# A change to a kernel

A Trainium2 kernel in raw Bass. Each change is traced through the code before it is run; then its result is given, and at the end why.

## The inputs

The reference program's inputs, by name, type and shape:

~~~text
x: float32 [16, 256, 2048]
ctx_4096: float32 [16, 256, 2048]
L0_ffn_W: float32 [2048, 2048]
L0_ffn_b: float32 [2048]
L0_ffn_A: float32 [64, 2048]
L0_ffn_B: float32 [2048, 64]
L0_ffn_gate_w: float32 [4, 2048]
L0_ffn_gate_b: float32 [4]
L1_xattn_conv_w: float32 [1, 2, 7]
L1_xattn_bn_gamma: float32 [1]
L1_xattn_bn_beta: float32 [1]
L1_ffn_router_weight: float32 [64, 2048]
L1_ffn_router_bias: float32 [64]
L1_ffn_expert_bias: float32 [64, 2048]
~~~

## The kernel

This version passes the check below. Parts that the changes do not touch are left out, as marked.

~~~python
import math
import numpy as np
import concourse.bass as bass
from concourse import mybir
from concourse.alu_op_type import AluOpType as ALU
from contextlib import ExitStack
FP32 = mybir.dt.float32
FP16 = mybir.dt.float16
BF16 = mybir.dt.bfloat16
UINT8 = mybir.dt.uint8
ACT = mybir.ActivationFunctionType
AX = mybir.AxisListType
# ... lines 13 to 40 left out
def counted(eng, n):
    return n if isinstance(n, int) else eng.snap(eng.to_reg(n))
def attention_phase(nc, x, ctx, xT, dft, x1, x1_squares, wT, w_rows, w_split, w_sums, w_cols, ctx_pairs, x_first, c_first, ident, vl, v_twice, last_squares, x_in2, c_in2, sums_out):
    NB, L, D = x.shape
    TT = L // P
    CW = 512
# ... lines 47 to 61 left out
    pb = lambda name, shape: stack.enter_context(nc.psum_tensor(name, shape, FP32))
# ... lines 63 to 66 left out
    with stack:
# ... lines 68 to 70 left out
        not_slot0 = sb("not_slot0", [P, 1])
# ... lines 72 to 78 left out
        kf = [sb(f"kf{i}", [P, 3, CW]) for i in range(2)]
        vf = [sb(f"vf{i}", [P, 3, CW]) for i in range(2)]
        pq, pe_, po_ = (sb(n, [P, 4, CW]) for n in ("prod_q", "prod_e", "prod_o"))
# ... lines 82 to 103 left out
        bx, by, bz, bu = (pb(n, [P, 2, 512]) for n in ("bx", "by", "bz", "bu"))
# ... lines 105 to 115 left out
        k_part, k_sb, v_sb, c_sb, wb_sb, fold_ok, e_sb = map(sem, (
            "k_part", "k_sb", "v_sb", "c_sb", "wb_sb", "w_folded", "e_sb"))
        p_mul, p_sum, top_a, top_cut, top_b, nmax_ok, w_cut, w_rec, ze_mul, ze_sum, zo_mul, zo_sum, odd_sb, apart_ok, joined_ok, x1_sum = map(sem, (
            "p_mul", "p_sum", "top_a", "top_cut", "top_b", "nmax_ok", "w_cut", "w_rec", "ze_mul", "ze_sum", "zo_mul", "zo_sum", "odd_sb", "apart_ok", "joined_ok", "x1_sum"))
# ... lines 120 to 144 left out
        def _(sp):
# ... lines 146 to 168 left out
            def step(it, k):
# ... lines 170 to 194 left out
                if h is not None:
                    kk = k - AFTER_I
                    s, c, bb = kk % 2, kk % CH, kk // CH
                    pair = counted(sp, it + bb // 2)
                    sp.wait_ge(x1_sum, CT * (h + 1))
                    sp.dma_start(x1[bass.ds(pair, 1), :, c * CT:(c + 1) * CT, bb % 2 * L:(bb % 2 + 1) * L].rearrange("a p j t -> p (a j) t"), xo[s][:]).then_inc(x1_out[s], 16)
# ... lines 201 to 218 left out
        def _(pool):
            pool.memset(not_slot0[:], 1.0).then_inc(const_set, 1)
            pool.memset(eps[:], EPS).then_inc(const_set, 1)
            pool.wait_ge(const_set, 2)
            pool.memset(not_slot0[0:1, :], 0.0).then_inc(const_set, 1)
            def add(out, products, added):
                v = products[:].rearrange("p (c w) n -> p c w n", w=2)
# ... lines 226 to 271 left out
            def spectrum_sum(it, k):
# ... lines 273 to 277 left out
                for a in range(2):
                    pool.wait_ge(p_mul, 2 * h + a + 1)
                    pool.tensor_tensor(pf[(k - AFTER_F) % 2][:, a, :], pq[:, 2 * a, :], pq[:, 2 * a + 1, :], ALU.add).then_inc(p_sum, 1)
# ... lines 281 to 323 left out
        def _(pe):
# ... lines 325 to 329 left out
            def step(it, k):
# ... lines 331 to 333 left out
                if f is not None:
# ... lines 335 to 338 left out
                    folded(bx, m_e, xe[kk % 2], q_mm)
# ... lines 340 to 342 left out
                    elif f == 1:
                        pe.wait_ge(k_sb, 1)
                    folded(by, m_e, ce[kk % 2], k_mm)
# ... lines 346 to 348 left out
                    elif f == 1:
# ... lines 350 to 362 left out
                if t is not None:
# ... lines 364 to 369 left out
                    for a in range(TT):
                        for j in range(CT):
                            mm = pe.transpose(by[:, a, j * P:(j + 1) * P], wk[s][:, j, a * P:(a + 1) * P], ident[:])
                    mm.then_inc(t_mm, 1)
                if f is not None:
                    s = (k - AFTER_F) % 2
                    pe.wait_ge(p_sum, 2 * f + 2)
                    pe.wait_ge(p_mul, 2 * (f + 1))
                    for j in range(CT):
                        for a in range(TT):
                            mm = pe.matmul(bx[:, j // 2, (j % 2) * L:(j % 2 + 1) * L], pf[s][:, a, j * P:(j + 1) * P], m_ic[:, a, :], start=a == 0, stop=a == TT - 1)
                        if j % 2:
                            mm.then_inc(c_mm, 1)
                if t is not None:
                    pe.wait_ge(fold_ok, 2 * (t + 1))
                    folded(by, m_e, we, we_mm)
# ... lines 386 to 392 left out
        def _(act):
            act.wait_ge(const_set, 3)
            def normalize(it, k):
# ... lines 396 to 401 left out
                for a in range(TT):
                    tile = xn[(kk // CH) % 2][:, a, c * CW:(c + 1) * CW]
                    act.activation(tile, tile, ACT.Identity, bias=nmr[:, a:a + 1], scale=rstd[:, a:a + 1]).then_inc(x_normed, 1)
            def split_step(it, k):
# ... lines 406 to 410 left out
                act.activation(w[:], w[:], ACT.Copy, scale=W_SCALE, accum_out=wcol[:, h:h + 1] if isinstance(h, int) else wcol[:, bass.ds(h, 1)]).then_inc(w_scaled, 1)
# ... lines 412 to 414 left out
                act.activation(wp[(k - 1) % 2][:, :, 0, :], w[:].rearrange("p (j n) -> p j n", n=P), ACT.Copy).then_inc(w_hi, 1)
            def last_rows(it, k):
# ... lines 417 to 425 left out
                act.activation(vl2[s][:], vl[s][:], ACT.Copy, scale=2.0).then_inc(vl2_ok, 1)
            def mean(it, k, a):
# ... lines 428 to 435 left out
                act.activation(xn[slot][:, a, :], xn[slot][:, a, :], ACT.Copy, accum_out=total[:, a:a + 1]).then_inc(ln_sum, 1)
                if a == TT - 1:
# ... lines 438 to 440 left out
                    act.activation(negative[:], total[:], ACT.Copy, scale=-1.0 / D).then_inc(ln_mean, 1)
# ... lines 442 to 454 left out
            def correlations(f, half):
# ... lines 456 to 458 left out
                act.activation(co[f % 2][:, 2 * half:2 * half + 2, :].rearrange("p j t -> p (j t)"), bx[:, half, :], ACT.Copy).then_inc(c_sb, 1)
            def step(it, k):
                f = chunk(it, k, AFTER_F)
                g = chunk(it, k, AFTER_I)
                t = chunk(it, k, AFTER_T)
                normalize(it, k)
                last_rows(it, k)
                split_step(it, k)
                mean(it, k, 1)
                squares(it, k, 1)
                if f is not None:
                    s = (k - AFTER_F) % 2
                    act.wait_ge(k_mm, f + 1)
# ... lines 472 to 479 stand in the diff
                    s = (k - AFTER_F) % 2
                    act.wait_ge(v_mm, f + 1)
                    if least(f, 2):
                        act.wait_ge(zo_mul, 2 * (f - 1))
                    act.activation(vf[s][:, 0:2, :], bz[:], ACT.Copy)
                    act.activation(vf[s][:, 2, :], bz[:, 0, :], ACT.Copy, scale=-1.0).then_inc(v_sb, 1)
                if t is not None:
                    s = (k - AFTER_T) % 2
                    act.wait_ge(top_b, CT * (t + 1))
                    act.activation(nmax[s][:], top[s][:, :, 0], ACT.Copy, scale=-1.0).then_inc(nmax_ok, 1)
# ... lines 490 to 496 left out
                if g is not None:
# ... lines 498 to 503 left out
                    act.activation(xo[s][:, :, 0:P - 1], bu[:].rearrange("p b (h t) -> p (b h) t", h=2)[:, :, 0:P - 1], ACT.Copy).then_inc(odd_sb, 1)
# ... lines 505 to 507 left out
                if h is not None:
                    w = wn[(k - 1) % 2]
                    act.wait_ge(wn_in[(k - 1) % 2], 16 * (h // 2 + 1))
                    act.activation(w[:], w[:], ACT.Copy, scale=W_SCALE, accum_out=wrow[:, h:h + 1]).then_inc(w_summed, 1)
                if t is not None:
# ... lines 513 to 515 left out
                    act.activation(wb[:], by[:, 1, :], ACT.Copy).then_inc(wb_sb, 1)
                b = batch(it, k - 3)
                if b is not None:
                    act.wait_ge(ln_mv, b + 1)
                    act.activation(std[:], var[:], ACT.Sqrt, bias=eps[:], scale=1.0 / D).then_inc(ln_std, 1)
# ... lines 521 to 530 left out
        def _(dve):
            dve.wait_ge(consts_in, 16 * N_CONST)
            def products(src, spectrum, out, mul):
                dve.tensor_tensor(out[:, 0:2, :], src, spectrum[:, 0:2, :], ALU.mult).then_inc(mul, 1)
                dve.tensor_tensor(out[:, 2:4, :], src, spectrum[:, 1:3, :], ALU.mult).then_inc(mul, 1)
# ... lines 536 to 559 left out
            def step(it, k):
# ... lines 561 to 563 left out
                if g is not None:
                    dve.wait_ge(wo_mm, g + 1)
                    if least(g, 1):
                        dve.wait_ge(zo_sum, g)
                    products(bz[:], vf[(k - AFTER_I) % 2], po_, zo_mul)
                scales(it, k)
                if t is not None:
                    s = (k - AFTER_T) % 2
                    cut_first(t, (2, 3))
                    for j in range(CT):
                        n_ready = counted(dve, CT * t + j + 1)
                        dve.wait_ge(consts_in, 16 * N_CONST)
                        dve.wait_ge(top_cut, n_ready)
                        dve.max(top[s][:, j, 8:16], wk[s][:, j, :]).then_inc(top_b, 1)
# ... lines 578 to 589 stand in the diff
                        dve.wait_ge(e_sb, CT * t + j - j % 2 + 2)
                        dve.scalar_tensor_tensor(wk[s][:, j, :], co[s][:, j, :], top[s][:, j, TOPK - 1:TOPK], bz[:, j // 2, (j % 2) * L:(j % 2 + 1) * L], ALU.is_ge, ALU.mult, accum_out=wsum[:, j:j + 1]).then_inc(w_cut, 1)
                    dve.wait_ge(w_cut, CT * (t + 1))
                    if least(t, 2):
                        dve.wait_ge(x1_sum, CT * (t - 1))
                    dve.reciprocal(wrec[s][:], wsum[:]).then_inc(w_rec, 1)
                variance(it, k)
                if g is not None:
                    kk = k - AFTER_I
                    s = kk % 2
# ... lines 600 to 614 left out
                if t is not None:
# ... lines 616 to 619 left out
                    dve.tensor_tensor(we[:, 0, :], by[:, 0, :], wb[:], ALU.add).then_inc(fold_ok, 1)
                    dve.tensor_tensor(we[:, 1, :], by[:, 0, :], wb[:], ALU.subtract).then_inc(fold_ok, 1)
# ... lines 622 to 631 left out
                if t is not None:
# ... lines 633 to 636 left out
                    products(by[:], kf[s], pe_, ze_mul)
# ... lines 638 to 640 left out
def ffn_phase(nc, x1, x1_squares, w_split, w_sums, w_cols, loraT, bias, gateT, gate_b, ctxT, ident_d, xn3, rows3, masks, feat, keep, bad, flag, gate_tiles, gate_in, conv_w, gamma, beta, x_first, c_first, x_in_first, c_in, sums_out):
    NPAIR, _, KT, T = x1.shape
    L = T // 2
    D = KT * P
    OT = KT
    R = loraT.shape[0]
    OG = w_split.shape[1]
# ... lines 648 to 657 left out
    GT, GU = 4, 8
# ... lines 659 to 679 left out
    with stack:
# ... lines 681 to 697 left out
        aug_a, aug_b = sb("aug_a", [P, OT * P], FP16), sb("aug_b", [P, OT * P], FP16)
        gh, gl = sb("gh", [P, KT, GC], FP16), sb("gl", [P, KT, GC], FP16)
        gmean = sb("gmean", [P, GC])
        wc = sb("w_cols_in", [P, KT // 2, OT // OG, 2])
        wcs, wsum = sb("w_sums_in", [P, OT, w_sums.shape[1] // OT]), sb("w_sums_col", [P, OT])
# ... lines 703 to 705 left out
        bcol = sb("bcol", [P, OT])
# ... lines 707 to 735 left out
        (k_in, spread_ok, wcs_ok, wsum_mm, cw_ok, gsum_mm, gmean_ok, gc_ok, g_hi, g_lo, bs_ok, bs_mm, bsum_ok, aug_hi, s_hi, aug_ok, id_ok, r_in, k_set, hi_ok, lo_ok, low2_ok, sq_ok, part_ok, sqsum_ok, fold_ok,
         g_mm, gsb_ok, t_mm, tok_ok, var2_ok, std2, rt_ok, rb_mm, r2_ok, sc_ok, low_ok, ready_ok, low_t, arhs_ok, w_used, out_mm, ev_ok, x2_ok,
         st3_mm, std3, r3t_ok, rb3_mm, r3_ok, xn3_ok, cmax_ok, smax_ok, csum_ok, xsum_ok,
         feat_ok, row_out, flag_mm, flag_ok, bn_ok, std_ok, guess_ok, off_ok, sign_ok, fin_ok, cut_ok, top_ok, kth_ok, mask_ok, bad_ok) = map(sem, (
             "k2_in", "w_sums_spread", "w_sums_ok", "w_sums_mm", "w_cols_ok", "gsum_mm", "gmean_ok", "g_centred", "g_hi", "g_lo", "lora_sum_ok", "lora_sum_mm", "lora_sums_ok", "aug_hi", "s_hi", "aug_ok", "ident16_ok", "red2_in", "k2_set", "x_hi", "x_lo", "x_lo2", "sq_ok", "part_ok", "sqsum_ok", "sq_fold",
             "g_mm", "gates_sb_ok", "tokens_mm", "token_ok", "var2_ok", "std2", "rstd2_ok", "r2_mm", "r2_ok", "sc_ok", "low_ok", "arhs_ready", "low_t", "arhs_ok", "w_used", "out_mm", "ev_ok", "x2_ok",
             "st3_mm", "std3", "rstd3_ok", "r3_mm", "r3_ok", "xn3_ok", "cmax_ok", "smax_ok", "csum_ok", "xsum_ok",
             "feat_ok", "row_out", "flag_mm", "flag_ok", "bn_ok", "std_ok", "guess_ok", "off_ok", "sign_ok", "fin_ok", "cut_ok", "top_ok", "kth_ok", "mask_ok", "bad_ok"))
        again = []
        block = stack.enter_context(nc.Block())
        SC_STEPS = 6
        N_IN = 128
        N_SET = 7 + WINDOW
        TOKENS = 15
        NORM3 = {2 + 2 * c: c for c in range(NCH)}
        FEAT = 4
        POOL_LOW = 2
# ... lines 753 to 767 stand in the diff
        is_last = lambda i: isinstance(i, int) and i == NPAIR - 1
        ended = lambda i: isinstance(i, int) and i == NPAIR
        def mask_steps(i, s, u, o):
            if first(i) and o in (1, 4):
                return (i, s, u, BEFORE + o + (o > 1)), (i, s, u, BEFORE + o + (o > 1) + 1)
            if first(i) and o < AHEAD:
                return (i, s, u, BEFORE + o + (o > 1) + (o > 4)),
            if o < KT - AHEAD:
                return (i, s, u, o + AHEAD),
            if not is_last(i) or o < KT - AHEAD + GT:
# ... lines 778 to 782 left out
        def _(sp):
            def load_w(o, c):
                n = (WQ * o + c) % WR
                sp.dma_start(ws[n][:].rearrange("p k a n -> p (k a n)"), w_split[o // OG, o % OG, :, c * CK:(c + 1) * CK, :, :].rearrange("p k a n -> p (k a n)")).then_inc(w_in[n], 16)
# ... lines 787 to 789 left out
            sp.dma_start(wc[:], w_cols.rearrange("p (i c j) -> p i c j", c=OT // OG, j=2)).then_inc(k_in, 16)
            sp.dma_start(wcs[:], w_sums.rearrange("p (o q) -> p o q", o=OT)).then_inc(k_in, 16)
            sp.dma_start(bcol[:], bias).then_inc(k_in, 16)
            sp.dma_start(ident[:], ident_d).then_inc(k_in, 16)
            for h in range(2):
                sp.dma_start(xr[1][h * R:(h + 1) * R, OT // OG:2 * OT // OG, :], loraT.rearrange("r (c n) -> r c n", n=T)).then_inc(k_in, 16)
# ... lines 796 to 799 left out
            def pair(i, s, u):
                for o in range(OT):
                    if o == 8 and not is_last(i):
                        sp.wait_ge(t_mm, i + 1)
                        if isinstance(i, int) and i == NPAIR - 2:
                            sp.wait_ge(sums_out[1], 16 * NPAIR)
                        sp.dma_start(red2[:], x1_squares[bass.ds(i + 1, 1), :, :].rearrange("a p t -> p (a t)")).then_inc(r_in, 16)
                    for c in range(WQ):
                        n = WQ * o + c
                        if n >= WR or not first(i):
                            sp.wait_ge(w_used, WQ * OT * i + n - WR + 1)
                            load_w(o, c)
# ... lines 812 to 819 left out
            pairs(sp, pair, tail)
        @block.gpsimd
        def _(pool):
# ... lines 823 to 864 left out
            def pair(i, s, u):
                for o in range(OT):
                    if o == 12 and not is_last(i):
                        low_part(i + 1, 1 - s)
                    norm3(i, 1 - s, o)
                    for im, _, _, om in mask_steps(i, s, u, o):
                        if (om >= GT or not first(im)) and om % GT >= 2:
                            load_next(im, om)
            pairs(pool, pair, lambda i, s, u: None)
        @block.tensor
        def _(pe):
            def setup():
# ... lines 877 to 882 left out
                pe.wait_ge(spread_ok, OT // OG)
                for c in range(OT // OG):
                    pe.matmul(w_rows[c][:], ones[:], xr[1][:, c, :], start=True, stop=True).then_inc(wsum_mm, 1)
                pe.wait_ge(bs_ok, 3)
                pe.matmul(ps_r[:, 0:R], ones[0:R, :], bsd[:], start=True, stop=True)
                pe.matmul(ps_r[:, R:R + 1], ones[:], bcs[:], start=True, stop=True).then_inc(bs_mm, 1)
            def main(i, o, between={}):
                b = o % RING
                def arrived(c):
                    n = WQ * o + c
                    pe.wait_ge(w_in[n % WR], 16 * (WQ * OT // WR) * i + 16 * (n // WR + 1))
                def product(k, a, x, start):
# ... lines 895 to 900 stand in the diff
                            arrived(k // CK)
                            pe.wait_ge(hi_ok, NCH * i + k // CK + 1)
                        product(k, 0, xh, k == 0)
                        product(k, 1, xh, False)
                    for k in range(KT):
                        c = k // CK
                        if k % CK == 0 and c >= POOL_LOW:
                            pe.wait_ge(low2_ok, (NCH - POOL_LOW) * i + c - POOL_LOW + 1)
                        elif k % CK == 0:
                            pe.wait_ge(lo_ok, POOL_LOW * i + c + 1)
# ... lines 911 to 914 left out
                    for k in range(KT):
                        if k in between:
                            between[k]()
                        if k % CK == 0:
                            arrived(k // CK)
                        for a, x in ((0, xh), (1, xh), (0, xl)):
                            mm = product(k, a, x, k == 0 and a == 0 and x is xh)
                        if k % CK == CK - 1:
                            mm.then_inc(w_used, 1)
            def correct(i, s, o):
# ... lines 925 to 930 stand in the diff
                pe.matmul(acc[o % RING][:], aug_b[:, o * P:(o + 1) * P], ar_b[:], start=False, stop=True).then_inc(out_mm, 1)
# ... lines 932 to 938 stand in the diff
                    for x, g in ((xh, gh), (xh, gl), (xl, gh)):
                        mm = pe.matmul(ps_g[0:GC, :], g[:, k, :], x[:, k, :], start=k == 0 and x is xh and g is gh, stop=k == KT - 1 and x is xl)
                mm.then_inc(g_mm, 1)
            def tokens(i):
                n_gates, n_used = counted(pe, i + 1), counted(pe, i)
                pe.wait_ge(r_in, 16 * (i + 1))
                pe.wait_ge(k_set, N_SET)
                pe.wait_ge(gsb_ok, n_gates)
                if first(i):
                    pe.wait_ge(gmean_ok, 1)
                else:
                    pe.wait_ge(k_set, N_SET)
                    pe.wait_ge(ready_ok, n_used)
                for q in range(QT):
                    pe.transpose(raw[:, q, :], gsb[:, q * P:(q + 1) * P], ident[0:GC, 0:GC])
                for q in range(QT):
                    mm = pe.matmul(sq2[:, q:q + 1], red2[:, q * P:(q + 1) * P], ones[:, 0:1], start=True, stop=True)
                mm.then_inc(t_mm, 1)
# ... lines 957 to 960 left out
            def corrections(i):
                pe.wait_ge(rt_ok, i + 1)
                if first(i):
                    pe.wait_ge(bsum_ok, 2)
                elif least(i, 2):
                    pe.wait_ge(r3_ok, i - 1)
                rows(rt, rb_mm)
                pe.wait_ge(ready_ok, i + 1)
                if first(i):
                    pe.wait_ge(id_ok, 1)
                for q in range(QT):
                    pe.matmul(ps_g[:, q * P:(q + 1) * P], ta[:, q, :, :].rearrange("p w r -> p (w r)"), ident16[:], start=True, stop=True)
                for q in range(QT):
                    mm = pe.matmul(ps_b[:, q * P:(q + 1) * P], tb[:, q, :], ident16[:], start=True, stop=True)
                mm.then_inc(low_t, 1)
# ... lines 976 to 994 left out
            def pair(i, s, u):
                for o in range(OT):
                    if o == LAG + 1:
                        main(i, o, {5 + 3 * first(i): lambda: corrections(i), 11 + 3 * first(i): lambda: correct(i, s, 0)})
                    elif o == LAG and first(i):
                        main(i, o, {8: lambda: tokens(i)})
                    else:
                        main(i, o)
                    if o == 0 and first(i):
                        setup()
                    if o == first(i):
                        gates(i)
                    if o == 1 and not first(i):
                        tokens(i)
                    for done in range(1 if o == LAG + 1 else o, o + 1 if o > LAG else 0):
                        correct(i, s, done)
                    if o == LAG + 1 and not first(i):
                        stats3(i)
                    if o == LAG + 2 and not first(i):
                        rows3_(i)
# ... lines 1015 to 1020 left out
            pairs(pe, pair, tail)
        @block.scalar
        def _(act):
            lora = xr[1][:, OT // OG:2 * OT // OG, :].rearrange("p c n -> p (c n)")
# ... lines 1025 to 1030 left out
            def high(i, s, n_in):
                for c in range(NCH):
                    k = slice(c * CK, (c + 1) * CK)
                    if not first(i):
                        act.wait_ge(w_used, WQ * OT * i - WQ + c + 1)
                    act.wait_ge(x_in[s][c], n_in)
                    act.activation(xh[:, k, :], xr[s][:, k, :], ACT.Copy).then_inc(hi_ok, 1)
            def gates(i):
# ... lines 1039 to 1041 left out
                act.activation(gsb[:], ps_g[0:GC, :], ACT.Copy, scale=1.0 / W_SCALE).then_inc(gsb_ok, 1)
            def deviation2(i):
                act.wait_ge(var2_ok, i + 1)
                if not first(i):
                    act.wait_ge(ready_ok, i)
                act.activation(std[:], v2[:], ACT.Sqrt, bias=eps[:]).then_inc(std2, 1)
            def corrections(i):
                act.wait_ge(rb_mm, i + 1)
                if not first(i):
                    act.wait_ge(x2_ok, OT * i)
                act.activation(r2[:], ps_r[:], ACT.Copy, scale=1.0 / W_SCALE).then_inc(r2_ok, 1)
                act.wait_ge(low_t, i + 1)
                if not first(i):
                    act.wait_ge(out_mm, OT * i)
                act.activation(ar_a[:], ps_g[:], ACT.Copy).then_inc(arhs_ok, 1)
                act.activation(ar_b[:], ps_b[:], ACT.Copy).then_inc(arhs_ok, 1)
            def deviation3(i):
# ... lines 1059 to 1062 left out
                act.activation(s3[:], ps_r[:, 0:QT], ACT.Sqrt, bias=eps[:], scale=1.0 / D).then_inc(std3, 1)
            def rows_(i):
# ... lines 1065 to 1067 left out
                act.activation(r3[:], ps_r[:], ACT.Copy).then_inc(r3_ok, 1)
            def sums(i, s, o):
                for n in range(4 * o, 4 * o + 4):
# ... lines 1071 to 1075 left out
                    act.activation(unread[:, 0, :], cf[n % 4][:], ACT.Copy, accum_out=fp[:, 1, n % 2, n // 2:n // 2 + 1]).then_inc(csum_ok, 1)
                    act.activation(unread[:, 1, :], xr[s][:, n // 2, (n % 2) * L:(n % 2 + 1) * L], ACT.Copy, accum_out=fp[:, 3, n % 2, n // 2:n // 2 + 1]).then_inc(xsum_ok, 1)
                if o == KT // 2 - 1:
                    act.wait_ge(xsum_ok, UNITS * i)
                    act.wait_ge(smax_ok, UNITS * i)
                    act.activation(feat[:, :, bass.ds(2 * (i - 1), 2), :], fp[:], ACT.Copy).then_inc(feat_ok, 1)
            def count(i, q, n):
# ... lines 1083 to 1092 left out
                if n == COUNTS - 1:
# ... lines 1094 to 1096 left out
                    act.activation(kth[q % 2][:], above[q % 2][:], ACT.Identity, bias=half[:], scale=-0.5).then_inc(fin_ok, 1)
# ... lines 1098 to 1109 left out
            def load_x1(i, s, u, c):
                if first(i):
                    act.wait_ge(wsum_mm, OT // OG)
                    act.wait_ge(aug_hi, 2)
                    act.wait_ge(aug_ok, OT // OG + 1)
# ... lines 1115 to 1128 left out
            def mask_slope(i, o):
# ... lines 1130 to 1133 left out
                act.activation(slope[o // GT % 2][:], st6[:, :, 2], ACT.Sqrt, scale=(0.5 / TOKENS_PER_STD) ** 2 / (SAMPLE // 2)).then_inc(std_ok, 1)
            def mask_first(i, o):
                if o % GT in (1, 2) and not ended(i):
                    count(i, o // GT, 2 * (o % GT) - 1)
            def mask_second(i, o):
                if o % GT < 3 and not ended(i):
                    count(i, o // GT, 2 * (o % GT))
            def step(i, s, u, o):
# ... lines 1142 to 1148 left out
                for im, _, _, om in masked[:1]:
                    mask_first(im, om)
                if not first(i) and FEAT <= o < FEAT + KT // 2:
                    sums(i, 1 - s, o - FEAT)
                for im, _, _, om in masked[:1]:
                    if om % GT == 0 and not ended(im):
                        mask_slope(im, om)
                if o == 14 and not is_last(i):
                    deviation2(i + 1)
                    act.wait_ge(x2_ok, OT * (i + 1))
                    square(square_at(i, NCH - 1), xr[s], NCH - 1)
                for im, _, _, om in masked[:1]:
                    mask_second(im, om)
# ... lines 1162 to 1166 left out
                if o in (4, 8, 12):
                    act.wait_ge(x2_ok, OT * i + o)
                    square(square_at(i, o // CK - 1), xr[s], o // CK - 1)
                if o == 15 and not is_last(i):
                    corrections(i + 1)
                for im, _, _, om in masked[1:]:
                    if om % GT == 0:
                        mask_slope(im, om)
                    mask_first(im, om)
                    mask_second(im, om)
            def pair(i, s, u):
                for o in range(OT):
                    step(i, s, u, o)
            def tail(i, s, u):
                act.wait_ge(part_ok, NCH * NPAIR - 1)
                for k in range(CK):
                    act.wait_ge(x2_ok, OT * NPAIR - CK + k + 1)
# ... lines 1184 to 1187 left out
                for o in range(KT // 2):
# ... lines 1189 to 1191 left out
                    elif o == 0:
# ... lines 1193 to 1195 left out
                    for c in range(NCH):
                        act.wait_ge(x_out[p][c], 16 * (NPAIR // 2))
                    act.wait_ge(m_out[p], 16 * (NPAIR // 2))
                act.wait_ge(row_out, 32 * NPAIR)
            high(0, 0, 16)
            act.wait_ge(k_set, N_SET)
            mask_slope(0, 0)
            mask_second(0, 0)
            act.wait_ge(k_in, N_IN)
            act.wait_ge(gc_ok, 2)
# ... lines 1206 to 1221 stand in the diff
            lora = xr[1][:, OT // OG:2 * OT // OG, :].rearrange("p c n -> p (c n)")
            def setup():
                dve.wait_ge(k_in, N_IN)
                dve.tensor_reduce(g32[:, :, WS].rearrange("p (i j) -> p i j", j=2), wc[:].rearrange("p i c j -> p i j c"), AX.X, ALU.add).then_inc(cw_ok, 1)
                dve.memset(g32[:, :, XS], 0.0).then_inc(id_ok, 1)
                dve.wait_ge(cw_ok, 1)
                dve.wait_ge(id_ok, 1)
                dve.tensor_scalar(g32[:, :, WS], g32[:, :, WS], 1.0 / W_SCALE, None, ALU.mult).then_inc(cw_ok, 1)
                dve.tensor_reduce(bs[:], lora[0:R, :], AX.X, ALU.add).then_inc(bs_ok, 1)
                dve.tensor_reduce(bcs[:], bcol[:], AX.X, ALU.add).then_inc(bs_ok, 1)
# ... lines 1232 to 1236 left out
                for c in range(OT // OG):
                    dve.tensor_tensor(xr[1][:, c, :].rearrange("p (j n) -> p j n", j=OG), ident[:].unsqueeze(1).broadcast_to([P, OG, P]), wsum[:, c * OG:(c + 1) * OG].unsqueeze(2).broadcast_to([P, OG, P]), ALU.mult).then_inc(spread_ok, 1)
            def setup_sums():
# ... lines 1240 to 1246 left out
                for c in range(OT // OG):
# ... lines 1248 to 1252 left out
                    dve.scalar_tensor_tensor(aug_b[SL:SL + 1, n], w_rows[c][SL:SL + 1, :], -1.0, aug_b[SL:SL + 1, n], ALU.mult, ALU.subtract).then_inc(aug_ok, 1)
# ... lines 1254 to 1260 left out
                dve.scalar_tensor_tensor(aug_a[R:P, :], lora[R:P, :], W_SCALE, aug_a[R:P, :], ALU.mult, ALU.subtract).then_inc(aug_ok, 1)
# ... lines 1262 to 1286 left out
            def variance2(i):
                n = TOKENS * i
                dve.wait_ge(t_mm, i + 1)
                if not first(i):
                    dve.wait_ge(tok_ok, n)
                else:
                    dve.wait_ge(bsum_ok, 2)
                dve.tensor_scalar(m2[:], raw[:, :, XS], 1.0 / D, None, ALU.mult).then_inc(tok_ok, 1)
                dve.tensor_scalar(m2b[:], raw[:, :, XS], 1.0 / D, bmean[:, 0:1], ALU.mult, ALU.add).then_inc(tok_ok, 1)
                dve.wait_ge(tok_ok, n + 1)
                dve.tensor_tensor(v2[:], m2[:], m2[:], ALU.mult).then_inc(tok_ok, 1)
                dve.wait_ge(tok_ok, n + 3)
                dve.scalar_tensor_tensor(v2[:], sq2, 1.0 / D, v2[:], ALU.mult, ALU.subtract).then_inc(var2_ok, 1)
            def tokens(i, s):
# ... lines 1301 to 1356 left out
            def first_guess(i, q):
                dve.wait_ge(std_ok, NGRP * i + q + 1)
                dve.scalar_tensor_tensor(guess[q % 2][:], slope[q % 2][:], -2.0 * z * TOKENS_PER_STD, st6[:, :, 1], ALU.mult, ALU.subtract).then_inc(guess_ok, 1)
# ... lines 1360 to 1434 left out
            def features(i, s, n):
                at = UNITS * (i - 1) + n
                n_used, n_now, n_next = counted(dve, at - 2), counted(dve, at + 1), counted(dve, at + 2)
                n_x2 = counted(dve, OT * i + (0 if ended(i) else FEAT + n // 4))
# ... lines 1439 to 1449 left out
                for b in range(2):
                    t = slice(b * L, (b + 1) * L)
                    dve.tensor_tensor_reduce(out=cf[(n + b) % 4][:], in0=mk[s][:, k, t], in1=xr[s][:, k, t], scale=1.0, scalar=NEG, op0=ALU.mult, op1=ALU.max,
                                             accum_out=fp[:, 0, b, k:k + 1]).then_inc(cmax_ok, 1)
                for b in range(2):
# ... lines 1455 to 1457 left out
                    dve.tensor_tensor_reduce(out=sf[b], in0=xr[s][:, k, t], in1=cf[(n + b) % 4][:], scale=1.0, scalar=NEG, op0=ALU.subtract, op1=ALU.max,
# ... lines 1459 to 1465 left out
            def take(i, s, o):
                at = OT * i + o
# ... lines 1468 to 1478 left out
            def mask_first(i, o):
                if o % GT in (1, 2) and not ended(i):
                    move_guess(i, o // GT, 2 * (o % GT) - 1)
            def mask_guess(i, o):
                if o % GT == 0 and not ended(i):
                    first_guess(i, o // GT)
            def mask_second(i, o):
                if o % GT < 2 and not ended(i):
                    move_guess(i, o // GT, 2 * (o % GT))
            def step(i, s, u, o):
# ... lines 1489 to 1491 left out
                for im, sm, um, om in masked[:1]:
                    mask_begin(im, om)
                if o <= 12 or is_last(i):
                    take(i, s, o)
                if o == 14 and not is_last(i):
                    variance2(i + 1)
                for im, sm, um, om in masked[:1]:
                    mask_first(im, om)
                if not is_last(i) and o == 12:
                    low_parts(i + 1, 1 - s)
                for im, sm, um, om in masked[:1]:
                    mask_guess(im, om)
                if o == 12 and not is_last(i):
                    for last in range(13, OT):
                        take(i, s, last)
                for im, sm, um, om in masked[:1]:
                    mask_step(im, sm, um, om)
                if o == 14 and not is_last(i):
                    tokens(i + 1, 1 - s)
                if is_last(i) and o == 12:
                    chunk_sums(i, 2)
                elif o in SUMS3 and not (is_last(i) and o > 12):
                    chunk_sums(i, SUMS3[o])
                for im, sm, um, om in masked[:1]:
                    mask_second(im, om)
                for im, sm, um, om in masked[1:]:
                    mask_begin(im, om)
                    mask_first(im, om)
                    mask_guess(im, om)
                    mask_step(im, sm, um, om)
                    mask_second(im, om)
            def pair(i, s, u):
                for o in range(OT):
                    step(i, s, u, o)
# ... lines 1526 to 1540 left out
                    if h + 2 < KT // 2:
                        last_scale(h + 2)
                    for n in range(4 * h, 4 * h + 4, 2):
                        features(i, 1 - s, n)
            first_low_parts()
            setup()
            moments(0, 0)
            first_guess(0, 0)
            mask_second(0, 0)
            setup_sums()
            for om in (1, 2):
# ... lines 1552 to 1562 stand in the diff
            pairs(dve, pair, tail)
    nc.clear_and_free_semaphores(sems)
    nc.all_engine_barrier()
    return again
def exact_masks_phase(nc, ctx_in_time, xn3, masks, feat, again, keep):
    NPAIR, _, KT, T = ctx_in_time.shape
    L = T // 2
    NEG = -3.0e38
    FULL, REST = keep // 8, keep % 8
    ROUNDS = FULL + (REST > 0)
    TAKES = 2 * (2 * ROUNDS + (REST > 0))
# ... lines 1574 to 1582 left out
    with stack:
# ... lines 1584 to 1596 left out
        def _(sp):
            sp.wait_ge(set_ok, 1)
            with sp.If(again[0] > 0):
                with sp.Fori(0, NPAIR) as i, sp.Fori(0, KT) as n:
# ... lines 1601 to 1611 left out
        def _(dve):
            dve.wait_ge(set_ok, 1)
            with dve.If(again[1] > 0):
                with dve.Fori(0, NPAIR) as i, dve.Fori(0, KT) as n:
# ... lines 1616 to 1662 left out
def gates_and_experts_phase(nc, feat, gate_tiles, gate_in, shift_d, keep, xn3, rows3, masks, att, routerT, router_b, expert_b, tail_rows, out):
    NPAIR, _, KT, T = xn3.shape
# ... lines 1665 to 1680 left out
    pb = lambda name, shape: stack.enter_context(nc.psum_tensor(name, shape, FP32))
    sem = lambda name: stack.enter_context(nc.semaphore(name))
    with stack:
# ... lines 1684 to 1724 left out
        x_in = [[sem(f"x3_in{i}_{c}") for c in range(NCH)] for i in range(2)]
        mk_in, s3_in, m3_in = ([sem(f"{n}{i}") for i in range(2)] for n in ("mk3_in", "s3_in", "m3_in"))
        stored = [sem(f"out_stored{i}") for i in range(NCH)]
        (k_in, k_set, rsum_mm, rsum_ok, g_ok, dev_mm, u_ok, x3_ok, sq_ok, half_ok, sq0_mm, lg_mm, lg_ok, tr_mm, step_ok, var_ok, std_ok, arg_ok, exp_ok, wd_ok,
         wt_mm, wds_ok, ab_mm, a1_ok, prod_ok, bias_mm, out_ok) = map(sem, (
             "k3_in", "k3_set", "rsum_mm", "rsum_ok", "g3_ok", "dev3_mm", "u3_ok", "x3_ok", "sq3_ok", "sq3_half", "sq0_mm", "lg_mm", "lg_ok", "tr_mm", "step_ok", "var4_ok", "std4_ok", "arg_ok", "exp_ok", "wd_ok",
             "wt3_mm", "wds_ok", "ab_mm", "a1_ok", "prod_ok", "bias_mm", "out_ok"))
        (shift_in, fy_ok, y_mm, y_ok, halo_mm, halo_ok, tap_ok, sum_ok, mu_mm, mu_ok, cen_ok, zsq_ok, zvar_mm, zstd_ok,
         rs_ok, sc_ok, bn_ok, sig_ok, back_mm, a2_ok, att_ok) = map(sem, (
             "shift_in", "fy_ok", "y_mm", "y_ok", "halo_mm", "halo_ok", "tap_ok", "z_sum_ok", "mu_mm", "mu_ok", "cen_ok", "zsq_ok", "zvar_mm", "zstd_ok",
# ... lines 1735 to 1749 stand in the diff
        @block.sync
        def _(sp):
            def load_masks(i, s):
                sp.dma_start(mk[s][:], masks[bass.ds(i, 1), :, :, :].rearrange("a p k t -> p (a k) t")).then_inc(mk_in[s], 16)
                sp.dma_start(s3[s][:], rows3[1:2, bass.ds(i, 1), :].rearrange("r a t -> r (a t)")).then_inc(s3_in[s], 16)
            sp.dma_start(shift, shift_d).then_inc(shift_in, 16)
            sp.dma_start(rt[:, :, 0:E], routerT.rearrange("(k p) e -> p k e", p=P)).then_inc(k_in, 16)
            sp.dma_start(rb[:], router_b.partition_broadcast(P)).then_inc(k_in, 16)
            sp.dma_start(eb[0:E, :], expert_b).then_inc(k_in, 16)
            sp.dma_start(eb[E:B, :], tail_rows[:, 0:D]).then_inc(k_in, 16)
# ... lines 1760 to 1767 left out
            def pair(i, s, u):
                load_means(i, s)
                if not is_last(i):
                    if least(i, 1):
                        n_gates = counted(sp, NH * i)
                        sp.wait_ge(k_in, 80)
                        sp.wait_ge(u_ok, n_gates)
                    load_masks(i + 1, 1 - s)
                for c in range(NCH):
                    if not is_last(i):
                        if least(i, 1):
                            n_used = counted(sp, NH * (i - 1) + CH * (c + 1))
                            sp.wait_ge(k_in, 80)
                            sp.wait_ge(prod_ok, n_used)
                        load_x(i + 1, 1 - s, c)
                    if least(i, 1):
                        n_out = counted(sp, KT * (i - 1) + CK * (c + 1))
                        sp.wait_ge(k_in, 80)
                        sp.wait_ge(out_ok, n_out)
                        store(i - 1, c)
# ... lines 1788 to 1796 left out
            pairs(sp, pair, tail)
        @block.gpsimd
        def _(pool):
# ... lines 1800 to 1817 left out
            def pair(i, s, u):
                for h in range(NH):
                    if h in (2, 5):
                        halve(i, 2 + h // 4)
                    if least(i, 1):
                        product(i, 1 - s, h)
                if not is_last(i):
                    halve(i + 1, 0)
                    halve(i + 1, 1)
# ... lines 1827 to 1831 left out
            pairs(pool, pair, tail)
        @block.tensor
        def _(pe):
# ... lines 1835 to 1865 left out
            def bias(i, s, u, k):
                if k >= RING:
                    pe.wait_ge(out_ok, KT * (i - 1) + k - RING + 1)
                elif least(i, 2):
# ... lines 1870 to 1880 left out
            def squares(i, c):
# ... lines 1882 to 1886 left out
                elif c == 0:
# ... lines 1888 to 1895 left out
            def pair(i, s, u):
                earlier = least(i, 1)
                def biases(*tiles):
                    if earlier:
                        for k in tiles:
                            bias(i, 1 - s, u + s - 1, k)
                biases(0, 1, 2)
                squares(i, 1)
                logits(i, s, 2)
                biases(3, 4, 5)
                logits(i, s, 3)
                if not is_last(i):
                    deviation(i + 1, 1 - s, u + s)
                squares(i, 2)
                biases(6, 7, 8)
                squares(i, 3)
                biases(9, 10, 11, 12, 13, 14, 15)
                pe.wait_ge(lg_ok, i + 1)
                if earlier:
                    pe.wait_ge(a1_ok, i)
                else:
                    pe.wait_ge(rsum_ok, 1)
                for q in range(QT):
                    mm = pe.transpose(raw[:, q, :], lgs[:, q * P:(q + 1) * P], ident[0:A, 0:A])
                mm.then_inc(tr_mm, 1)
                if not is_last(i):
                    logits(i + 1, 1 - s, 0)
                    logits(i + 1, 1 - s, 1)
                    squares(i + 1, 0)
                weights(i, s)
# ... lines 1926 to 1931 left out
            pairs(pe, pair, tail)
        @block.scalar
        def _(act):
            act.wait_ge(k_set, 7)
            act.wait_ge(y_mm, 1)
            act.activation(y[:, :, PAD:PAD + W], yt, ACT.Copy).then_inc(y_ok, 1)
            act.wait_ge(rsum_mm, 1)
            act.activation(rsum[:], rw_ps[:, 0:E], ACT.Copy).then_inc(rsum_ok, 1)
# ... lines 1940 to 1945 left out
            act.activation(rs[:], tot[:, 2:4], ACT.Sqrt, bias=eps[:], scale=1.0 / N).then_inc(zstd_ok, 1)
            act.wait_ge(bn_ok, 4)
            act.activation(z, z, ACT.Sigmoid).then_inc(sig_ok, 1)
            def gates(i, s, c):
                if least(i, 1):
                    act.wait_ge(u_ok, NH * (i - 1) + CH * (c + 1))
                for k in range(c * CK, (c + 1) * CK):
                    for bb in range(2):
                        b = 2 * i + bb
                        t = slice(bb * L, (bb + 1) * L)
                        g = act.activation(gc[c][:, k - c * CK, t], mk[s][:, k, t], ACT.Identity, bias=att[:, 1, k % 2, bass.ds(b, 1), k // 2], scale=att[:, 0, k % 2, bass.ds(b, 1), k // 2])
                g.then_inc(g_ok, 1)
            def squares(i, s, c):
# ... lines 1959 to 1961 left out
                elif least(i, 1):
                    act.wait_ge(lg_mm, i)
                act.activation(sq[c % (NCH - 1)][:], xr[s][:, c * CK:(c + 1) * CK, :], ACT.Square).then_inc(sq_ok, 1)
            def pair(i, s, u):
                follows = not is_last(i)
                squares(i, s, 2)
                if follows:
                    act.wait_ge(mk_in[1 - s], 16 * (u + s + 1))
                    gates(i + 1, 1 - s, 0)
                squares(i, s, 3)
                if follows:
                    gates(i + 1, 1 - s, 1)
                act.wait_ge(lg_mm, i + 1)
                if least(i, 1):
                    act.wait_ge(tr_mm, i)
                act.activation(lgs[:], lw[0:A, :], ACT.Copy).then_inc(lg_ok, 1)
                if follows:
                    gates(i + 1, 1 - s, 2)
                    squares(i + 1, 1 - s, 0)
                    gates(i + 1, 1 - s, 3)
                act.wait_ge(var_ok, i + 1)
                act.activation(r4[:], r4[:], ACT.Sqrt, bias=eps[:]).then_inc(std_ok, 1)
                act.wait_ge(arg_ok, i + 1)
                act.activation(sc[:], lt[:], ACT.Exp).then_inc(exp_ok, 1)
                if follows:
                    squares(i + 1, 1 - s, 1)
                act.wait_ge(wt_mm, i + 1)
                if least(i, 2):
                    act.wait_ge(bias_mm, KT * (i - 1))
                act.activation(wds[s][0:A, :], rw_ps[0:A, :], ACT.Copy).then_inc(wds_ok, 1)
                act.wait_ge(ab_mm, i + 1)
                if least(i, 2):
                    act.wait_ge(prod_ok, NH * (i - 1))
                act.activation(a1[s][:], rw_ps[:], ACT.Identity, bias=ones[:, 0:1]).then_inc(a1_ok, 1)
# ... lines 1996 to 2001 left out
            pairs(act, pair, lambda: None)
        @block.vector
        def _(dve):
# ... lines 2005 to 2122 left out
            def pair(i, s, u):
                def outputs(*tiles):
                    if least(i, 1):
                        for k in tiles:
                            output(i, 1 - s, k)
                def ahead(h):
                    if not is_last(i):
                        x3(i + 1, 1 - s, u + s, h)
                x3(i, s, u, 4)
                x3(i, s, u, 5)
                x3(i, s, u, 6)
                outputs(0, 1, 2)
                x3(i, s, u, 7)
                outputs(3, 4, 5, 6)
                ahead(0)
                outputs(7, 8, 9)
                ahead(1)
                outputs(10, 11, 12, 13, 14, 15)
                routing(i, s, u)
# ... lines 2142 to 2146 left out
            pairs(dve, pair, tail)
def autocorrelation_lora_ffn_channel_attention_experts(nc, t):
# ... lines 2149 to 2162 left out
    sem = lambda name: stack.enter_context(nc.semaphore(name))
# ... lines 2164 to 2219 left out
~~~

## The check

Each version is built for the chip and then run in the instruction-level simulator with its race detector on. The run must end, and the outputs must be finite and agree with the reference within bounds. A version can fail by a data race, a semaphore race, a deadlock, NaN or inf, wrong values, a read of memory that it has not written, or a refusal by the build. The simulator fills memory that was never written with NaN and refuses most reads of bytes that still belong to an earlier tile. The race detector takes semaphore waits and drains, with what follows from them, as order. Queue order serves between TensorE's matmuls and transposes, except in the row-tile case below; on another engine it does not order a compute instruction's write after an earlier compute instruction's read, whatever the distance. It also counts as data races, when nothing orders them, two engines on one PSUM bank and 32-partition quadrant, reads included; two matmuls from different row tiles of one tiling mode into one bank and quadrant; and two Pool instructions in which different Q7 cores both read or both write the same 16 partitions, the cores being counted from each operand's start partition. A wait on an engine's compute instruction covers its earlier compute instructions. Most reads of SBUF or PSUM bytes last written under another tensor's name are refused, padding included.

## Change 1, to the kernel above

~~~diff
--- before.py
+++ after.py
@@ -472,8 +472,8 @@
                     if least(f, 2):
                         act.wait_ge(ze_mul, 2 * (f - 1))
                     act.activation(kf[s][:, 0, :], by[:, 0, :], ACT.Copy).then_inc(k_part, 1)
+                    act.activation(kf[s][:, 1, :], by[:, 1, :], ACT.Copy, scale=not_slot0[:]).then_inc(k_part, 1)
                     act.activation(kf[s][:, 2, :], by[:, 0, :], ACT.Copy, scale=-1.0).then_inc(k_part, 1)
-                    act.activation(kf[s][:, 1, :], by[:, 1, :], ACT.Copy, scale=not_slot0[:]).then_inc(k_part, 1)
                     act.wait_ge(k_part, 3 * f + 3)
                     act.activation(kf[s][0:1, 2, :], by[0:1, 1, :], ACT.Copy).then_inc(k_sb, 1)
                 if f is not None:
@@ -578,12 +578,15 @@
                 if f is not None:
                     s = (k - AFTER_F) % 2
                     dve.wait_ge(q_mm, f + 1)
-                    dve.wait_ge(k_sb, f + 1)
+                    dve.wait_ge(k_part, 3 * f + 1)
                     dve.scalar_tensor_tensor(kf[s][0:1, 0, :], vl2[s][0:1, :], L / 2.0, by[0:1, 0, :], ALU.mult, ALU.add).then_inc(dc_ok, 1)
                     if least(f, 1):
                         dve.wait_ge(p_sum, 2 * f)
                     dve.wait_ge(dc_ok, f + 1)
-                    products(bx[:], kf[s], pq, p_mul)
+                    dve.wait_ge(k_part, 3 * f + 2)
+                    dve.tensor_tensor(pq[:, 0:2, :], bx[:], kf[s][:, 0:2, :], ALU.mult).then_inc(p_mul, 1)
+                    dve.wait_ge(k_sb, f + 1)
+                    dve.tensor_tensor(pq[:, 2:4, :], bx[:], kf[s][:, 1:3, :], ALU.mult).then_inc(p_mul, 1)
                 if t is not None:
                     s = (k - AFTER_T) % 2
                     for j in range(CT):
@@ -753,15 +756,8 @@
         SUMS3 = {7: 0, 9: 1, 13: 2, 15: 3}
         AHEAD, BEFORE = 2 * GT, GT + 2
         def pairs(eng, pair, tail):
-            pair(0, 0, 0)
-            pair(1, 1, 0)
-            if NPAIR > 4:
-                with eng.Fori(1, NPAIR // 2 - 1) as it:
-                    pair(2 * it, 0, it)
-                    pair(2 * it + 1, 1, it)
-            if NPAIR > 2:
-                pair(NPAIR - 2, 0, NPAIR // 2 - 1)
-                pair(NPAIR - 1, 1, NPAIR // 2 - 1)
+            for i in range(NPAIR):
+                pair(i, i % 2, i // 2)
             tail(NPAIR, 0, NPAIR // 2)
         least = lambda i, n: not isinstance(i, int) or i >= n
         first = lambda i: not least(i, 1)
@@ -895,6 +891,8 @@
                     return pe.matmul(acc[b][:], ws[(WQ * o + k // CK) % WR][:, k % CK, a, :], x[:, k, :], start=start, stop=False)
                 if o >= RING or not first(i):
                     pe.wait_ge(x2_ok, OT * i + o - RING + 1)
+                elif o == 2:
+                    pe.wait_ge(aug_ok, OT // OG)
                 if o == 0:
                     for k in range(KT):
                         if k % CK == 0:
@@ -925,6 +923,7 @@
                 if o == 0:
                     if first(i):
                         pe.wait_ge(s_hi, 2 * (OT // OG))
+                        pe.wait_ge(aug_ok, OT // OG + 1)
                         pe.wait_ge(aug_hi, 2)
                     pe.wait_ge(arhs_ok, 2 * (i + 1))
                 pe.matmul(acc[o % RING][:], aug_a[:, o * P:(o + 1) * P], ar_a[:], start=False, stop=False)
@@ -932,7 +931,7 @@
             def gates(i):
                 if first(i):
                     pe.wait_ge(g_lo, 1)
-                    pe.wait_ge(aug_ok, OT // OG + 1)
+                    pe.wait_ge(aug_ok, 1)
                 else:
                     pe.wait_ge(arhs_ok, 2 * i)
                 for k in range(KT):
@@ -1206,16 +1205,17 @@
             act.activation(gh[:], g32, ACT.Copy, scale=W_SCALE).then_inc(g_hi, 1)
             act.activation(aug_a[:], lora, ACT.Copy, scale=W_SCALE).then_inc(aug_hi, 1)
             act.activation(aug_b[0:R, :], lora[0:R, :], ACT.Copy, scale=W_SCALE).then_inc(aug_hi, 1)
-            for om in (1, 2):
-                mask_first(0, om)
-                mask_second(0, om)
+            mask_first(0, 1)
+            mask_second(0, 1)
             gates(0)
+            mask_first(0, 2)
+            mask_second(0, 2)
+            deviation2(0)
             mask_slope(0, GT)
             mask_second(0, GT)
-            deviation2(0)
+            corrections(0)
             mask_first(0, GT + 1)
             mask_second(0, GT + 1)
-            corrections(0)
             pairs(act, pair, tail)
         @block.vector
         def _(dve):
@@ -1552,11 +1552,11 @@
                 mask_first(0, om)
                 mask_second(0, om)
             moments(0, 1)
+            variance2(0)
+            first_guess(0, 1)
+            tokens(0, 0)
+            mask_second(0, GT)
             mask_step(0, 0, 0, GT)
-            first_guess(0, 1)
-            mask_second(0, GT)
-            variance2(0)
-            tokens(0, 0)
             mask_first(0, GT + 1)
             mask_step(0, 0, 0, GT + 1)
             mask_second(0, GT + 1)
@@ -1735,15 +1735,8 @@
              "zrs_ok", "zsc_ok", "zbn_ok", "sig_ok", "back_mm", "a2_ok", "att_ok"))
         block = stack.enter_context(nc.Block())
         def pairs(eng, pair, tail):
-            pair(0, 0, 0)
-            pair(1, 1, 0)
-            if NPAIR > 4:
-                with eng.Fori(1, NPAIR // 2 - 1) as it:
-                    pair(2 * it, 0, it)
-                    pair(2 * it + 1, 1, it)
-            if NPAIR > 2:
-                pair(NPAIR - 2, 0, NPAIR // 2 - 1)
-                pair(NPAIR - 1, 1, NPAIR // 2 - 1)
+            for i in range(NPAIR):
+                pair(i, i % 2, i // 2)
             tail()
         is_last = lambda i: isinstance(i, int) and i == NPAIR - 1
         least = lambda i, n: not isinstance(i, int) or i >= n
~~~

### Trace

1. The diff, in order.
- ACT attention step: the `kf[s][:, 1, :]` copy (reads `by[:, 1, :]`) moves ahead of the `kf[s][:, 2, :]` copy (reads `by[:, 0, :]`). Semaphore `k_part`.
- DVE attention step: the `k_sb` wait before the `dc_ok` instruction becomes `k_part` at 3f+1. The `products` call is opened into two multiplies, the first after `k_part` at 3f+2 and the second after `k_sb`.
- FFN `pairs`: the loop is unrolled in Python.
- PE `main`: new wait on `aug_ok` at `OT // OG` for o == 2 of the first pair.
- PE `correct`: new wait on `aug_ok` at `OT // OG + 1`. PE `gates`: the `aug_ok` wait drops to 1.
- ACT prologue: counts, `gates(0)`, `deviation2(0)` and `corrections(0)` are reordered.
- DVE prologue: `variance2`, `first_guess`, `tokens`, `mask_second` and `mask_step` are reordered.
- Last phase `pairs`: unrolled likewise.

2. `k_part` counts. ACT increments it three times per chunk, always by one engine in FIFO order. For f = 0 the values are 1 after slot 0, 2 after slot 1, 3 after slot 2. For f = 1 they are 4, 5, 6; for a general f they are 3f+1, 3f+2, 3f+3. The DVE waits therefore name slot 0 written, then slot 1 written. Each wait has one set of increments that can meet it, since the count is monotone and from one engine. `act.wait_ge(k_part, 3 * f + 3)` still covers all three copies before the partition-0 overwrite of slot 2. The counts agree.

3. SBUF data in `kf`. Does the DVE write of `kf[s][0:1, 0, :]` meet an ACT access to the same bytes? The slot 0 copy is complete at 3f+1, and the later ACT instructions write slots 1 and 2 only. No overlap. The first multiply reads slots 0 and 1: slot 0 by `k_part` and `dc_ok` at f+1, slot 1 by `k_part` at 3f+2. The second reads slots 1 and 2, slot 2 including its partition-0 row by `k_sb` at f+1. The SBUF side closes. The output `pq` keeps its two halves and its `p_mul` increments of two per chunk, so the Pool waits at 2h+a+1 still name the right halves.

4. PSUM. `by` is `[P, 2, 512]` in FP32, so 512 × 4 = 2048 bytes per row: `by[:, 0, :]` is exactly one bank and `by[:, 1, :]` the next. The ACT stream per chunk is now:
- read bank 0, `k_part` 3f+1;
- read bank 1, `k_part` 3f+2;
- read bank 0 with `scale=-1.0`, `k_part` 3f+3;
- wait, then read `by[0:1, 1, :]`, `k_sb` f+1.

The DVE instruction is `dve.scalar_tensor_tensor(kf[s][0:1, 0, :], vl2[s][0:1, :], L / 2.0, by[0:1, 0, :], ALU.mult, ALU.add)`. It reads bank 0 of `by` on partition 0, so quadrant 0. Its waits are `q_mm` at f+1 and `k_part` at 3f+1.

5. Can the third ACT copy run beside that read? For f = 0, `k_part` becomes 1 when the slot 0 copy completes. DVE passes `k_part >= 1`, and `q_mm >= 1` is met by PE work issued before the `k_mm` group. ACT still has the bank 1 copy and then the second bank 0 copy ahead of it. The ACT side waits on nothing from DVE between these copies: no `dc_ok` wait stands there. DVE waits for nothing at 3f+3 before its read. No path in either direction orders the ACT bank 0 read with the DVE bank 0 read. For f = 1 the same holds with 4 against 6, and for the last chunk with 3f+1 against 3f+3. The earlier `k_sb` wait had covered all four ACT reads listed in step 4; the change removes that cover for this instruction.

6. Do two reads count? The Trainium skill's PSUM page says that any two engines on one bank and 32-partition quadrant collide, ScalarE read with VectorE read included, and that a different address in the bank does not help. The check names it too. The moved copy order lengthens the likely gap in time, by placing the bank 1 copy between the reads, but it supplies no order.

7. The multiplies read `bx`, not `by`. ACT's `bx` reads are in `correlations`, after PE writes that wait for `p_mul` at 2(f+1), so no new pair arises there.

8. FFN waits. `aug_ok` receives `OT // OG` increments from the loop in `setup_sums` plus one from the `aug_a` subtract, as far as printed, so `OT // OG + 1` is reachable. PE issues `setup()` after `main(0, 0)` and so `wsum_mm` precedes the wait in `main(0, 2)`; DVE `setup_sums` does not need PE beyond `setup` in the printed lines. Which banks `w_rows` shares with `acc` is left out. The lowered wait in `gates` may rest on the same left-out lines; nothing printed shows a fault.

9. Prologue order. ACT: `deviation2(0)` waits for `var2_ok`, from DVE `variance2(0)`, which now comes before `first_guess(0, 1)`. `first_guess(0, 1)` waits for `std_ok`, from `mask_slope(0, GT)`, which follows `deviation2(0)`. `mask_second(0, GT)` on ACT comes before `corrections(0)` and its guess comes before DVE `tokens(0, 0)`. These chains run forward on both queues; no cycle appears in the printed lines.

10. The two unrolls give i = 0, 1, …, NPAIR−1 with slot i % 2 and u = i // 2, the values the loop form gave. Predicates such as `least` and `is_last` take integers already. Code size grows, the arithmetic does not change.

11. Weighing. The unordered ACT and DVE reads of `by` bank 0, quadrant 0, occur in every chunk from the first, in the attention phase, which precedes the FFN. They stand on printed lines and on every schedule nothing orders them. The forecast is that the race detector reports a PSUM bank conflict there.

Verdict before the run: it fails with a data race (chance of passing: 4 in 100).

### Result

The version failed with a data race.

~~~text
PsumBankConflict: PSUM bank conflict (core 0): DVE READ(by) and the earlier Activation READ(by) both use PSUM bank 2, partitions 0-31, and nothing orders them: the earlier instruction is Activation instruction #37 and engine DVE is only synchronized with Activation instructions through #35.
Prior Instruction I-6659 : ACT Activation out=[dt.float32@kf0_set+1024:[[1536, 128], [1, 512]]] in=[dt.float32@by_set:[[1024, 128], [1, 512]], 0, -1, 0] func=ActivationFunctionType.Copy  update:S[k_part]++1
Current Instruction I-9904 : DVE TensorScalarPtr wait:S[k_part]>=1 out=[dt.float32@kf0_set:[[1536, 1], [1, 512]]] in=[dt.float32@att_set:[[512, 1], [1, 512]], 128, dt.float32@by_set:[[1024, 1], [1, 512]]] op0=AluOpType.mult reverse0=False op1=AluOpType.add reverse1=False apply_transpose=False is_tensor_scalar_addr=False is_scalar_tensor_tensor=True is_tensor_tensor_scan=False negate_second_output=False  update:S[k_mean_ok]++1
~~~

## Trying a fix

Step 5 found it: the DVE read of `by` waits for `k_part` at 1, while Activation #37, the `scale=-1.0` copy into `kf0_set+1024`, reads PSUM bank 2 again and makes the count 3. The DVE read must wait for that third increment.

~~~diff
--- before.py
+++ after.py
@@ -579,10 +579,9 @@
                     s = (k - AFTER_F) % 2
                     dve.wait_ge(q_mm, f + 1)
-                    dve.wait_ge(k_part, 3 * f + 1)
+                    dve.wait_ge(k_part, 3 * f + 3)
                     dve.scalar_tensor_tensor(kf[s][0:1, 0, :], vl2[s][0:1, :], L / 2.0, by[0:1, 0, :], ALU.mult, ALU.add).then_inc(dc_ok, 1)
                     if least(f, 1):
                         dve.wait_ge(p_sum, 2 * f)
                     dve.wait_ge(dc_ok, f + 1)
-                    dve.wait_ge(k_part, 3 * f + 2)
                     dve.tensor_tensor(pq[:, 0:2, :], bx[:], kf[s][:, 0:2, :], ALU.mult).then_inc(p_mul, 1)
                     dve.wait_ge(k_sb, f + 1)
~~~

At 3f+3 all three full copies are complete, so both reads of the first `by` bank precede the DVE read; the remaining partition-0 copy reads the other bank. The first multiply still runs before `k_sb`, and the removed wait is implied. The second multiply keeps `k_sb`. The increment is reachable without DVE. The main risk is a second fault in the reordered FFN prologue or the lowered `aug_ok` wait, which rest on left-out lines. Chance of passing: 72 in 100.

The patched version passed the check.

The run confirms that the count `3 * f + 3` closes the reported read pair and that no second fault shows in the simulator; the patched version was not run on a chip. The patch cures the fault. The third increment is not reachable wholly without DVE: from chunk 2 on, ACT waits for `ze_mul` at `2 * (f - 1)` before its copies. It needs nothing from the DVE instruction that now waits for it. The patch gives up the overlap of the DVE read with both later full copies, while the first multiply still does not wait for `k_sb`. Dropping the `3 * f + 2` wait was not run alone, but the higher count implies it.

## Why change 1 failed

Two engines may not use one PSUM bank and 32-partition quadrant unordered, reads included: the check states it, and the Trainium skill's PSUM page reports `PSUM_COLLISION` for a ScalarE read with a VectorE read, with mostly wrong data. A chip is harmed whenever the reads overlap; how often they do here was not run. Before the change `dve.wait_ge(k_sb, f + 1)` stood ahead of the DVE read, after the four ACT reads of `by` that step 4 lists.

The trace in hindsight. Step 5 decided it, with step 4 giving the banks and step 6 the rule; these hold.

Steps 8 and 9 rested partly on left-out lines, namely which banks `w_rows` shares and the bodies of the prologue helpers. The patched version differs from the failing one only in the DVE attention-step waits, so the moved `aug_ok` waits, the prologue order and the unrolled pairs pass in the simulator as they stand. That settles nothing about a chip. The trace named no second fault, and the run showed none.

To carry over. When a wait between two of TensorE, ScalarE and VectorE is lowered to an earlier count, list the other engine's accesses to the same PSUM bank and 32-partition quadrant that the old count covered and the new one does not, reads included, and check that each is still ordered, by the new count or by another wait. Having the data written in SBUF is not enough.
